# A change to a kernel

A Trainium2 kernel in raw Bass. Each change is traced through the code before it is run; then its result is given, and at the end why.

## The inputs

From the reference program:

~~~python
kernel_name = 'mk_gnn_preln_d1_gnn_r8_fece94'
_drawn_inputs = setup_inputs
def setup_inputs(seed: int=0):
    np.random.seed(seed)
    _w = jnp.asarray
    def _rec_inputs():
        import jax
        import jax.numpy as jnp
        _gk = jax.random.key(seed)
        x = -6.415e-05 + 1 * jax.random.normal(jax.random.fold_in(_gk, 1), (1250, 1024), jnp.float32)
        _s = jax.random.randint(jax.random.fold_in(_gk, 2), (20000,), 0, 1250, jnp.int32)
        _d = jax.random.randint(jax.random.fold_in(_gk, 3), (20000,), 0, 1250, jnp.int32)
        _loop = jnp.arange(1250, dtype=jnp.int32)
        src = jnp.concatenate([_s, _d, _loop])
        dst = jnp.concatenate([_d, _s, _loop])
        _o = jnp.argsort(dst, stable=True)
        src = src[_o]
        dst = dst[_o]
        return (x, src, dst)
    x, src, dst = _rec_inputs()
    def _L0_gnn_setup():
        import jax, jax.numpy as jnp
        import numpy as np
        N_NODES = 1250
        N_EDGES = 10000
        D = 1024
        def _sage_sum(h, src, dst, Ws, Wn, b):
            h_neigh = jax.ops.segment_sum(h[src], dst, num_segments=N_NODES)
            return h @ Ws + h_neigh @ Wn + b
        key = jax.random.key(seed)
        ks = jax.random.split(key, 8)
        s = 1.0 / np.sqrt(D)
        x = jax.random.normal(ks[0], (N_NODES, D), dtype=jnp.float32)
        edge_index = jax.random.randint(ks[1], (2, N_EDGES), 0, N_NODES, dtype=jnp.int32)
        Ws1 = jax.random.normal(ks[2], (D, D), dtype=jnp.float32) * s
        Wn1 = jax.random.normal(ks[3], (D, D), dtype=jnp.float32) * s
        b1 = jnp.zeros((D,), dtype=jnp.float32)
        Ws2 = jax.random.normal(ks[4], (D, D), dtype=jnp.float32) * s
        Wn2 = jax.random.normal(ks[5], (D, D), dtype=jnp.float32) * s
        b2 = jnp.zeros((D,), dtype=jnp.float32)
        return {'x': x, 'edge_index': edge_index, 'Ws1': Ws1, 'Wn1': Wn1, 'b1': b1, 'Ws2': Ws2, 'Wn2': Wn2, 'b2': b2}
    _L0_gnn_all = _L0_gnn_setup()
    _L0_gnn_in = {k: v for k, v in _L0_gnn_all.items() if k in ('Ws1', 'Wn1', 'b1', 'Ws2', 'Wn2', 'b2')}
    del _L0_gnn_all
    return {'x': x, 'src': src, 'dst': dst, 'L0_gnn_Ws1': _L0_gnn_in['Ws1'], 'L0_gnn_Wn1': _L0_gnn_in['Wn1'], 'L0_gnn_b1': _L0_gnn_in['b1'], 'L0_gnn_Ws2': _L0_gnn_in['Ws2'], 'L0_gnn_Wn2': _L0_gnn_in['Wn2'], 'L0_gnn_b2': _L0_gnn_in['b2']}
def setup_inputs(seed=0):
    import zlib
    import numpy as np
    out = dict(_drawn_inputs(seed))
    spreads = {'L0_gnn_b1': (0.0, 0.8), 'L0_gnn_b2': (0.0, 0.8)}
    factors = {}
    for name, (base, spread) in spreads.items():
        noise = np.random.default_rng([zlib.crc32(name.encode()), seed]).standard_normal(out[name].shape)
        drawn = base * np.exp(spread * noise) if base else spread * noise
        out[name] = jnp.asarray(drawn.astype(out[name].dtype))
    for name, factor in factors.items():
        out[name] = (out[name] * factor).astype(out[name].dtype)
    return out
~~~

## The kernel

This version passes the check below. Parts that the changes do not touch are left out, as marked.

~~~python
import concourse.bass as bass
from concourse import mybir
from contextlib import ExitStack
F32 = mybir.dt.float32
F32R = mybir.dt.float32r
F16 = mybir.dt.float16
I32 = mybir.dt.int32
ALU = mybir.AluOpType
ACT = mybir.ActivationFunctionType
P = 128
N = 1250
D = 1024
E = 41250
KF = D // P
NT = -(-N // P)
LAST = N - (NT - 1) * P
NPAD = NT * P
HALF = D // 2
HI, LO = 0, 1
PRODUCTS = ((HI, HI), (HI, LO), (LO, HI))
CH = ((0, 416), (416, 416), (832, 418))
WIN = 16
NW = NPAD // WIN
WPT = P // WIN
ROW = 5
ROWX = 16
EROWS = E // ROW
SAMPLE = 3
# ... lines 29 to 46 left out
KB = KF // 2
MB = NT // 2
ROWS2 = MB * P
LEFT = {1: ((0, 0), (1, 1), ALU.add), 2: ((1, 0), (1, 1), ALU.add), 3: ((0, 0),), 4: ((1, 1),),
        5: ((0, 0), (0, 1), ALU.add), 6: ((1, 0), (0, 0), ALU.subtract), 7: ((0, 1), (1, 1), ALU.subtract)}
RIGHT = {1: ((0, 0), (1, 1), ALU.add), 2: ((0, 0),), 3: ((0, 1), (1, 1), ALU.subtract), 4: ((1, 0), (0, 0), ALU.subtract),
         5: ((1, 1),), 6: ((0, 0), (0, 1), ALU.add), 7: ((1, 0), (1, 1), ALU.add)}
TARGETS = {1: ((0, 0, ALU.add), (1, 1, ALU.add)), 2: ((1, 0, ALU.add), (1, 1, ALU.subtract)),
           3: ((0, 1, ALU.add), (1, 1, ALU.add)), 4: ((0, 0, ALU.add), (1, 0, ALU.add)),
           5: ((0, 0, ALU.subtract), (0, 1, ALU.add)), 6: ((1, 1, ALU.add),), 7: ((0, 0, ALU.add),)}
SEQUENCE = (("s", 3), ("s", 6), ("y", 7), ("s", 7), ("y", 4), ("s", 4), ("y", 1), ("s", 1), ("y", 5), ("s", 5),
            ("y", 2), ("s", 2), ("y", 3), ("y", 6))
# ... lines 59 to 66 stand in the diff
    return sum(new_left(q) for q in range(p)) * KB - (not new_left(p)) * KB + k
def left_is_sum(p):
    return len(LEFT[SEQUENCE[p][1]]) == 3
def right_is_sum(p):
    return len(RIGHT[SEQUENCE[p][1]]) == 3
def left_sums(p):
# ... lines 73 to 80 stand in the diff
        blocks = [(what, row, col) for row, col, _ in TARGETS[m]]
        for i in range(MB):
            for row, col, op in TARGETS[m]:
                yield p, i, row, col, op, "ACT" if what == "y" and (what, row, col) not in seen else "DVE"
        seen.update(blocks)
def evicted(engine, g):
    return sum(e[5] == engine and e[0] * MB + e[1] <= g for e in evictions())
def writes_of(what, row, col, i):
    seen, found = {"ACT": 0, "DVE": 0}, []
    for p, j, r, c, _, engine in evictions():
        seen[engine] += 1
        if (SEQUENCE[p][0], r, c, j) == (what, row, col, i):
# ... lines 93 to 113 left out
def stage1_order():
    order, w = [], 0
    for n, slab in enumerate(slab_sequence()):
# ... lines 117 to 121 left out
def y1_ends():
    events = stage1_order()
    return {max(p for p, e in enumerate(events) if e[:2] == ("y1", i)): i for i in range(EARLY, 2 * NT)}
def sync_order():
    ends = y1_ends()
    yield ("windows", EARLY - 1)
    for p, event in enumerate(stage1_order()):
# ... lines 129 to 138 left out
def scalar_order():
    ends = y1_ends()
    slabs = [p for p, event in enumerate(stage1_order()) if event[:2] == ("y1", NT - 1)]
    for p, event in enumerate(stage1_order()):
# ... lines 143 to 146 left out
        if p - SLAB_LAG in slabs:
            yield ("slab", slabs.index(p - SLAB_LAG))
def vector_order():
    yield from (("hot", u) for u in range(HOT_AHEAD))
    slabs = [p for p, event in enumerate(stage1_order()) if event[:2] == ("y1", NT - 1)]
    for p, event in enumerate(stage1_order()):
        if event[0] == "count" and event[1] % 2 == 0 and event[1] // 2 + HOT_AHEAD < NS:
            yield ("hot", event[1] // 2 + HOT_AHEAD)
        if p - LO_LAG in slabs:
            yield ("slab", slabs.index(p - LO_LAG))
# ... lines 157 to 162 stand in the diff
        def at(name, shape, dt, offset):
            return nc.alloc_sbuf_tensor_at(name, shape, dt, offset=base + offset)
        def sem(name):
            return ctx.enter_context(nc.semaphore(name))
        AT0 = 2 * KF * NPAD * 4
        R0 = AT0 + NT * NPAD * 4
        W0 = R0 + 2 * HALF * 4 * NT
        HT = at("HT", [P, 2, KF, NPAD], F32R, 0)
        AT = at("AT", [P, NT, NPAD], F32R, AT0)
        xin = at("xin", [P, NT, D], F32, AT0)
        hbuf = at("hbuf", [P, 2, D], F32, AT0 + NT * D * 4)
        W = at("W", [P, KF, 2, HALF], F32R, W0)
        W_raw = at("W_raw", [P, KF, 2, HALF], F32, W0)
# ... lines 176 to 193 left out
        assert o <= W0, o - W0
# ... lines 195 to 201 left out
        zeros = at("zeros", [P, P], F16, o); o += up(P * 2)
        assert o <= HOT_END, o - HOT_END
        o = W0 + KF * 2 * HALF * 4
        y1_out = at("y1_out", [P, 2, HALF], F32, o); o += up(2 * HALF * 4)
        C0 = o
        h1T = at("h1T", [P, KF, NPAD], F32, R0)
        ST0 = W0 + 5 * 2 * HALF * 4
        W_st = at("W_st", [P, 2, KF, P], F32R, ST0)
        W_st_raw = at("W_st_raw", [P, 2, KF, P], F32, ST0)
        y_st = at("y_st", [P, 2, NT, P], F32R, ST0 + 2 * D * 4)
# ... lines 212 to 229 stand in the diff
        mv = at("mv", [P, 2, 2], F32, o); o += 32
        degree = at("degree", [P, NG], F32, o); o += up(NG * 4)
        check = at("check", [P, 1], F32, o); o += 32
        ones = at("ones", [P, 1], F32, o); o += 32
        ones_f16 = at("ones_f16", [P, 1], F16, o); o += 32
        norm = at("norm", [P, 2, 2], F32, o); o += 32
        unused = at("unused", [P, 8], F32, o); o += 32
        minus_half = at("minus_half", [P, 1], F32, o); o += 32
        flag_f = at("flag_f", [P, 1], F32, o); o += 32
        flag = at("flag", [1, 1], I32, o); o += 32
        assert base + o <= nc.sbuf_usable_end, (base + o, nc.sbuf_usable_end)
        PS = ctx.enter_context(nc.psum_tensor("PS", [P, 8, 512], F32))
        PSF = PS[:, :, :].rearrange("p b n -> p (b n)")
        edges_in = sem("edges_in"); consts_in = sem("consts_in"); b2_in = sem("b2_in")
        x_in_t = [sem(f"x_in_{t}") for t in range(NT)]; x_in_first = sem("x_in_first")
        setup = sem("setup"); pool_self = sem("pool_self"); dve_self = sem("dve_self"); act_self = sem("act_self")
        src_split = sem("src_split"); edges_cast = sem("edges_cast"); rows_saved = sem("rows_saved")
        sampled = sem("sampled"); counted = sem("counted"); row_found = sem("row_found")
        windows_in = [sem(f"windows_in_{a}") for a in range(NT)]
        clipped = sem("clipped"); rebased = sem("rebased")
        warm = sem("warm"); var_ready = sem("var_ready"); norm_self = sem("norm_self"); norm_ready = sem("norm_ready")
        h_ready = sem("h_ready"); h_turned = sem("h_turned"); ht_hi = sem("ht_hi"); ht_lo = sem("ht_lo")
        w_raw = [sem(f"w_raw_{k}") for k in range(KF)]
        w_hi = sem("w_hi"); w_lo = sem("w_lo"); w_used = sem("w_used")
        iotas = sem("iotas"); hot_ready = sem("hot_ready"); hot_free = sem("hot_free"); counts_saved = sem("counts_saved")
        y1_done = sem("y1_done"); y1_freed = sem("y1_freed"); y1_saved = [sem(f"y1_saved_{i}") for i in range(2)]
        check_ready = sem("check_ready"); check_summed = sem("check_summed"); flag_ready = sem("flag_ready")
        g_self = sem("g_self"); g_ready = sem("g_ready"); g_free = sem("g_free"); g_counts = sem("g_counts"); g_saved = sem("g_saved"); g_written = sem("g_written")
# ... lines 258 to 267 stand in the diff
        y2_hi = sem("y2_hi"); y2_lo = sem("y2_lo"); out_ready = sem("out_ready"); out_saved = sem("out_saved")
        BR1, Y1_BANKS = 6, 2
        COUNT_BANKS = (4, 5)
        ACH = ((0, 4), (4, 4), (8, 2))
        CHBANK = ((0, 1, 2), (3, 4, 5))
        def h1_block(row, col, k):
            return h1T[:, col * KB + k, row * ROWS2:(row + 1) * ROWS2]
        def result(what, row, col, i):
            return (s2 if what == "s" else y2)[:, row * MB + i, col * HALF:(col + 1) * HALF]
        def wait_step(engine, n):
            p, k = divmod(n, KB)
            if k == KB - 1:
                engine.wait_ge(tile_done, (p + 1) * MB)
            else:
                engine.wait_ge(step_done, p * (KB - 1) + k + 1)
        block = ctx.enter_context(nc.Block())
        @block.sync
        def _(sp):
# ... lines 286 to 290 left out
            def load_w(m, half, k):
                sp.dma_start(W_raw[:, k, LO, :],
                             m[k * P:(k + 1) * P, half * HALF:(half + 1) * HALF]).then_inc(w_raw[k], 16)
# ... lines 294 to 296 left out
            sp.dma_start(xin[:, 0, 0:HALF], x[0:P, 0:HALF]).then_inc(x_in_first, 16)
            sp.dma_start(xin[:, 0, HALF:D], x[0:P, HALF:D]).then_inc(x_in_t[0], 16)
# ... lines 299 to 321 left out
            def save_y1(i):
                (half, t), r = divmod(i, NT), rows_of(i % NT)
                sp.wait_ge(y1_freed, Y1_BANKS + i + 1)
                sp.dma_start(y1_dram[t * P:t * P + r, half * HALF:(half + 1) * HALF],
# ... lines 326 to 332 left out
            def load_w_st(j):
                sp.dma_start(W_st_raw[:, LO, :, :],
                             ws1[:, j * P:(j + 1) * P].rearrange("(k p) c -> p k c", p=P)).then_inc(wst_in, 16)
            for what, n in sync_order():
                if what == "slab":
                    slab_used(n)
                    load_w(wn1, 1, n)
                elif what == "w_st":
                    sp.wait_ge(w_used, KF - 1 + 2)
                    load_w_st(0)
                elif what == "windows":
                    load_windows(n)
                else:
                    save_y1(n)
            sp.wait_ge(flag_ready, 1)
            redo = sp.value_load(flag[0:1, 0:1], min_val=0, max_val=1)
            with sp.If(redo != 0):
                sp.wait_ge(counts_saved, NG)
# ... lines 351 to 360 stand in the diff
                    sp.wait_ge(h1_done, j)
                sp.dma_start(y_st_raw[:, LO, 0:NT - 1, :],
# ... lines 363 to 404 stand in the diff
                        load_x(0, t)
            for half in range(2):
                for t in range(NT):
                    r = rows_of(t)
                    sp.wait_ge(out_ready, half * NT + t + 1)
                    sp.dma_start(out[t * P:t * P + r, half * HALF:(half + 1) * HALF],
                                 s2[:r, t, half * HALF:(half + 1) * HALF]).then_inc(out_saved, 16)
            sp.wait_ge(out_saved, 2 * NT * 16)
        @block.gpsimd
        def _(pool):
# ... lines 415 to 429 left out
            def w_low(n, k):
                pool.wait_ge(w_hi, n + 1)
                nc.gpsimd.tensor_tensor(W[:, k, LO, :], W_raw[:, k, LO, :], W[:, k, HI, :].bitcast(F32),
                                        ALU.subtract).then_inc(w_lo, 1)
# ... lines 434 to 458 left out
            for a in range(NT):
                pool.wait_ge(windows_in[a], WPT * 16)
                rows = window_edges[:, a * WPT:(a + 1) * WPT, :]
                place = rows[:, :, 2 * ROW:3 * ROW]
                def in_pairs(field):
                    return rows[:, :, field * ROW:(field + 1) * ROW].rearrange("p (u e) i -> p u e i", e=2)
                def pairs(tile):
                    return tile[:, a * SPW:(a + 1) * SPW, :, :].rearrange("p u i e -> p u e i")
                nc.gpsimd.tensor_copy(pairs(pair_m), in_pairs(0))
                nc.gpsimd.tensor_tensor(place, place, win_start[:, a * WPT:(a + 1) * WPT].unsqueeze(2).to_broadcast([P, WPT, ROW]),
                                        ALU.subtract).then_inc(clipped, 1)
                pool.wait_ge(clipped, 2 * a + 1)
# ... lines 471 to 505 stand in the diff
        def _(act):
            def w_high(n, k):
                act.wait_ge(w_raw[k], 16 * (n // KF + 1))
                nc.scalar.activation(W[:, k, HI, :], W_raw[:, k, LO, :], ACT.Copy).then_inc(w_hi, 1)
            def save_y1(i):
                r = rows_of(i % NT)
                act.wait_ge(y1_done, i + 1)
                if i >= 2:
                    act.wait_ge(y1_saved[i % 2], 16 * (i // 2))
                nc.scalar.activation(y1_out[:r, i % 2, :], PS[:r, BR1 + i % Y1_BANKS, :], ACT.Copy).then_inc(y1_freed, 1)
            def transposed_high(t):
                r, b = rows_of(t), 2 * (t % 2)
                act.wait_ge(h_turned, t + 1)
                nc.scalar.activation(HT[:, HI, :, t * P:t * P + r],
                                     PSF[:, b * 512:b * 512 + D].rearrange("p (k c) -> p k c", k=KF)[:, :, 0:r],
                                     ACT.Copy).then_inc(ht_hi, 1)
# ... lines 522 to 548 left out
            def w_st_high(j):
                act.wait_ge(wst_in, 16 * j + 16)
                nc.scalar.activation(W_st[:, HI, :, :], W_st_raw[:, LO, :, :], ACT.Copy).then_inc(wst_hi, 1)
            def save_counts(g):
                n = min(GROUP, NW - g * GROUP)
                act.wait_ge(hot_free, 2 * HOT + g * GROUP + n)
                nc.scalar.activation(
                    AT[:, :, g * GROUP * WIN:(g * GROUP + n) * WIN].rearrange("p c (w d) -> p c w d", w=n),
                    PS[:, COUNT_BANKS[g % 2], 0:n * NCOL].rearrange("p (w c d) -> p c w d", w=n, c=NT),
                    ACT.Copy, accum_out=degree[:, g:g + 1]).then_inc(counts_saved, 1)
            for what, n in scalar_order():
                if what == "slab":
                    w_high(KF + n, n)
                elif what == "count":
                    save_counts(n)
                else:
                    if n == 2 * NT - 1:
                        w_st_high(0)
                    save_y1(n)
            act.wait_ge(flag_ready, 1)
            redo = act.value_load(flag[0:1, 0:1], min_val=0, max_val=1)
            with act.If(redo != 0):
                for t in range(NT):
                    act.wait_ge(g_counts, t + 1)
                    if t:
# ... lines 574 to 582 stand in the diff
                nc.scalar.activation(y_st[:LAST, HI, NT - 1, :], y_st_raw[:LAST, LO, NT - 1, :], ACT.Copy).then_inc(yst_hi, 1)
            def h1_save(j, parity):
                act.wait_ge(h1_done, j + 1)
                for c, (o_, w_) in enumerate(CH):
                    nc.scalar.activation(h1T[:, bass.ds(j, 1), o_:o_ + w_], PS[:, CHBANK[parity][c], 0:w_].unsqueeze(1),
# ... lines 588 to 599 stand in the diff
                        g = p * MB + i
                        act.wait_ge(tile_done, g + 1)
                        if (row, col) == (1, 1):
                            act.wait_ge(x2_biased[0], NT)
                        nc.scalar.activation(result("y", row, col, i), PS[:, BANKS2[g % 8], :], ACT.Copy).then_inc(act_evicted, 1)
            def y2_split_high(half, t):
                r = rows_of(t)
                act.wait_ge(left_summed, left_sums(10 if half == 0 else len(SEQUENCE) - 1))
                act.wait_ge(dve_evicted, writes_of("y", t // MB, half, t % MB)[-1][2])
# ... lines 609 to 614 stand in the diff
                    h1_save(KF - 1, 1)
                if new_left(p):
                    if left_is_sum(p):
                        act.wait_ge(left_summed, left_sums(p) - KB + k + 1)
                        whole = left_sum[:, k, LO, :]
                    else:
                        if n >= KB:
                            wait_step(act, n - KB)
# ... lines 623 to 633 stand in the diff
                    y2_split_high(0, n - 11 * KB)
            evict(len(SEQUENCE) - 1)
            for t in range(NT):
                y2_split_high(1, t)
        @block.vector
        def _(dve):
            count = [0]
            def chain(ins):
                ins.then_inc(dve_self, 1)
                count[0] += 1
                dve.wait_ge(dve_self, count[0])
            def statistics(t):
                r = rows_of(t)
                if t == 0:
                    dve.wait_ge(x_in_first, 16)
                    nc.vector.bn_stats(stats[:r, t % 2, 0, :], xin[:r, t, 0:HALF])
# ... lines 650 to 652 left out
                if t:
                    nc.vector.bn_stats(stats[:r, t % 2, 0, :], xin[:r, t, 0:HALF])
                chain(nc.vector.bn_stats(stats[:r, t % 2, 1, :], xin[:r, t, HALF:D]))
                chain(nc.vector.bn_aggr(mv[:r, t % 2, :], stats[:r, t % 2, :, :].rearrange("p a b -> p (a b)")))
                nc.vector.tensor_scalar(mv[:r, t % 2, 1:2], mv[:r, t % 2, 1:2], EPS, None, ALU.add)
                nc.vector.tensor_scalar(mv[:r, t % 2, 0:1], mv[:r, t % 2, 0:1], -1.0, None, ALU.mult).then_inc(var_ready, 1)
            def low_of_h(t):
                r, b = rows_of(t), 2 * (t % 2)
                dve.wait_ge(ht_hi, t + 1)
                nc.vector.tensor_tensor(
                    HT[:, LO, :, t * P:t * P + r],
                    PSF[:, b * 512:b * 512 + D].rearrange("p (k c) -> p k c", k=KF)[:, :, 0:r],
                    HT[:, HI, :, t * P:t * P + r].bitcast(F32), ALU.subtract).then_inc(ht_lo, 1)
            def cast_edges():
# ... lines 667 to 670 left out
                def column(part):
                    return edge_f16[:, :, part * ROW:(part + 1) * ROW]
# ... lines 673 to 678 left out
            def sample_edges():
                dve.wait_ge(edges_cast, 1)
                dve.wait_ge(setup, 3)
                first = edge_f16[:, :, 2 * ROW:2 * ROW + 1].rearrange("p (q s) o -> p q (s o)", s=SAMPLE)[:, :, 0:1]
                nc.vector.tensor_tensor(samples[:, :, :], win_start[:EP, :].unsqueeze(1).to_broadcast([EP, NSAMP, NW]),
                                        first.to_broadcast([EP, NSAMP, NW]), ALU.is_gt).then_inc(sampled, 1)
            def find_rows():
                dve.wait_ge(counted, 1)
                chain(nc.vector.tensor_scalar(row_f[:, :], PS[0:1, 5, 0:NW], float(SAMPLE), float(-SAMPLE), ALU.mult, ALU.add))
# ... lines 688 to 711 left out
            def w_low(n, k):
                dve.wait_ge(w_hi, n + 1)
                nc.vector.tensor_tensor(W[:, k, LO, :], W_raw[:, k, LO, :], W[:, k, HI, :].bitcast(F32),
                                        ALU.subtract).then_inc(w_lo, 1)
            for what, n in vector_order():
                if what == "hot":
# ... lines 718 to 729 left out
            with dve.If(redo != 0):
                nc.vector.tensor_copy(edges[:, :, :, :].rearrange("p r a c -> p r (a c)"), edge_f16[:, :, 0:3 * ROW])
                for c in range(NT):
                    nc.vector.tensor_scalar(any_iota[:, c, :], iota_m[:, :, 0], float(c * ANY * KEY), None, ALU.add).then_inc(g_self, 1)
                nc.vector.memset(zeros[:, :], 0.0).then_inc(g_free, 2)
                dve.wait_ge(g_self, NT)
                for t in range(NT):
                    if t:
                        dve.wait_ge(g_ready, t * EPP)
                    nc.vector.tensor_scalar(any_key[:, :, :], edges[:, :, 2, :], float(-t * P), -1.0, ALU.add, ALU.max).then_inc(g_self, 1)
                    dve.wait_ge(g_self, NT + 3 * t + 1)
                    nc.vector.tensor_scalar(any_key[:, :, :], any_key[:, :, :], float(P), None, ALU.min).then_inc(g_self, 1)
                    dve.wait_ge(g_self, NT + 3 * t + 2)
                    nc.vector.scalar_tensor_tensor(any_key[:, :, :], edges[:, :, 1, :], float(ANY), any_key[:, :, :],
                                                   ALU.mult, ALU.add).then_inc(g_self, 1)
                    dve.wait_ge(g_self, NT + 3 * t + 3)
                    with dve.Fori(0, RPP // 2) as pair:
                        for q in range(2 * ROW):
                            odd, i = divmod(q, ROW)
                            dve.wait_ge(g_free, pair * (2 * ROW) + (t * EPP + q + 1))
                            nc.vector.tensor_scalar(any_m[:EP, q % 2, :], iota_m[:EP, :, 0],
# ... lines 751 to 770 stand in the diff
                for q, i, row, col, op, engine in evictions():
                    if q == p and engine == "DVE":
                        g, t = p * MB + i, row * MB + i
                        r = rows_of(t) if what == "s" else P
                        earlier = [w for w in writes_of(what, row, col, i) if w[0] < p]
                        if earlier:
                            dve.wait_ge(dve_evicted if earlier[-1][1] == "DVE" else act_evicted, earlier[-1][2])
                        else:
                            dve.wait_ge(x2_biased[col], t + 1)
                        dve.wait_ge(tile_done, g + 1)
                        dve.wait_ge(act_evicted, evicted("ACT", g))
                        c = result(what, row, col, i)[:r, :]
                        nc.vector.tensor_tensor(c, c, PS[:r, BANKS2[g % 8], :], op).then_inc(dve_evicted, 1)
                        done[0] += 1
            def y2_split_low(half, t):
                r, c = rows_of(t), slice(half * HALF, (half + 1) * HALF)
                dve.wait_ge(y2_hi, half * NT + t + 1)
                nc.vector.tensor_tensor(y2_low[:r, t, c], y2[:r, t, c], y2_high[:r, 1 - half, t, :].bitcast(F32),
# ... lines 789 to 795 stand in the diff
                    dve.wait_ge(left_hi, left_number(p, k) + 1)
# ... lines 797 to 805 stand in the diff
                    y2_split_low(0, n - 11 * KB)
            evict(len(SEQUENCE) - 1)
            for t in range(NT):
                y2_split_low(1, t)
            for half in range(2):
                for t in range(NT):
                    g, r = PARTIALS + half * NT + t, rows_of(t)
                    c = s2[:r, t, half * HALF:(half + 1) * HALF]
                    dve.wait_ge(dve_evicted, done[0])
                    dve.wait_ge(tile_done, g + 1)
                    nc.vector.tensor_tensor(c, c, PS[:r, BANKS2[g % 8], :], ALU.add).then_inc(out_ready, 1)
        @block.tensor
        def _(pe):
            def count_window(w):
                g, col, (u, e) = group_of(w), w % GROUP * NCOL, divmod(w, 2)
# ... lines 821 to 823 left out
                for i in range(ROW):
                    ins = nc.tensor.matmul(PS[:, COUNT_BANKS[g % 2], col:col + NCOL], hot_m[:, u % HOT, i, :, e],
                                           hot_n[:, u % HOT, i, :, e], start=i == 0, stop=i == ROW - 1)
                ins.then_inc(hot_free, 1)
            def slab_products(bank, t, k, first, last):
                r = rows_of(t)
                for m, (a, b) in enumerate(PRODUCTS):
                    ins = nc.tensor.matmul(PS[:r, bank, :], HT[:, a, k, t * P:t * P + r], W[:, k, b, :],
                                           start=first and m == 0, stop=last and m == 2)
                return ins
            def y1_products(i, k, first, last):
                (half, t), bank = divmod(i, NT), BR1 + i % Y1_BANKS
                if first:
                    pe.wait_ge(y1_freed, i + 1)
                    pe.wait_ge(ht_lo, t + 1)
                if t == 0:
                    pe.wait_ge(w_lo, half * KF + k + 1)
                ins = slab_products(bank, t, k, first, last)
                if last:
                    ins.then_inc(y1_done, 1)
                elif t == NT - 1:
# ... lines 845 to 870 left out
            for what, *rest in stage1_order():
                n, step = (rest + [None])[0], rest[1:]
                if what == "y1":
                    i, k = n, step[0]
                    y1_products(i, k, k == first_slab(i), k == last_slab(i))
                elif what == "count":
# ... lines 877 to 882 left out
            with pe.If(redo != 0):
                for t in range(NT):
# ... lines 885 to 887 left out
                    for bank, (c, n) in enumerate(ACH):
                        nc.tensor.matmul(PS[:, bank, 0:n * P], zeros[:EP, :], any_n[:EP, 0, c * P:(c + n) * P], start=True, stop=False)
                    with pe.Fori(0, RPP // 2) as pair:
                        for q in range(2 * ROW):
                            pe.wait_ge(g_ready, pair * (2 * ROW) + (t * EPP + q + 1))
                            for bank, (c, n) in enumerate(ACH):
# ... lines 894 to 896 left out
                    for bank, (c, n) in enumerate(ACH):
# ... lines 898 to 901 left out
            def feature_tile(j, parity, dt):
                banks = CHBANK[parity]
                pe.wait_ge(h1_freed, j * 3 + 1)
                pe.wait_ge(wst_lo, j + 1)
                for k in range(KF):
                    for m, (a, b) in enumerate(PRODUCTS):
                        for c, (o_, w_) in enumerate(CH):
# ... lines 909 to 912 left out
                for s in range(NT):
                    r = rows_of(s)
                    for part in (HI, LO):
                        for c, (o_, w_) in enumerate(CH):
                            ins = nc.tensor.matmul(PS[:, banks[c], 0:w_], y_st[:r, part, s, :].bitcast(dt),
                                                   AT[:r, s, o_:o_ + w_].bitcast(dt),
                                                   start=False, stop=s == NT - 1 and part == LO)
                ins.then_inc(h1_done, 1)
            def bank_free(g):
                if g < 8:
                    if g >= 2:
                        pe.wait_ge(h1_freed, 1 + 3 + 3 * (KF if BANKS2[g] > 2 else KF - 1))
                elif g - 8 < PARTIALS:
                    pe.wait_ge(act_evicted, evicted("ACT", g - 8))
                    pe.wait_ge(dve_evicted, evicted("DVE", g - 8))
                else:
                    pe.wait_ge(out_ready, g - 8 - PARTIALS + 1)
# ... lines 930 to 936 stand in the diff
                            bank_free(g)
                        for j, (a, b) in enumerate(PRODUCTS):
                            ins = nc.tensor.matmul(PS[:, BANKS2[g % 8], :], left[:, k, a, i * P:(i + 1) * P], right[:, KB - 1 - k, b, :],
                                                   start=k == 0 and j == 0, stop=k == KB - 1 and j == 2)
                        if k == KB - 1:
                            ins.then_inc(tile_done, 1)
                    if k < KB - 1:
                        ins.then_inc(step_done, 1)
            def neighbours(half, t, dt):
                g = PARTIALS + half * NT + t
                bank_free(g)
                for s in range(NT):
                    r = rows_of(s)
                    if t == 0:
                        pe.wait_ge(y2_lo, half * NT + s + 1)
                    for part in (HI, LO):
                        y = y2_high[:r, 1 - half, s, :] if part == HI else y2_low[:r, s, half * HALF:(half + 1) * HALF]
                        ins = nc.tensor.matmul(PS[:rows_of(t), BANKS2[g % 8], :],
                                               AT[:r, s, t * P:t * P + rows_of(t)].bitcast(dt), y.bitcast(dt),
                                               start=s == 0 and part == HI, stop=s == NT - 1 and part == LO)
                ins.then_inc(tile_done, 1)
            for want, dt in ((0, F32R), (1, F32)):
                with pe.If(redo == want):
                    with pe.Fori(0, KF // 2) as q:
                        for parity in range(2):
                            feature_tile(q * 2 + parity, parity, dt)
                    for p in range(len(SEQUENCE)):
                        partial_products(p)
                    for half in range(2):
                        for t in range(NT):
                            neighbours(half, t, dt)
def kernel(x, src, dst, L0_gnn_Ws1, L0_gnn_Wn1, L0_gnn_b1, L0_gnn_Ws2, L0_gnn_Wn2, L0_gnn_b2):
# ... lines 969 to 973 left out
    for name, a in (("x", x), ("src", src), ("dst", dst), ("ws1", L0_gnn_Ws1), ("wn1", L0_gnn_Wn1), ("b1", L0_gnn_b1),
                    ("ws2", L0_gnn_Ws2), ("wn2", L0_gnn_Wn2), ("b2", L0_gnn_b2)):
        a = np.ascontiguousarray(a)
        arrays[name + "_in"] = a
        args.append(nc.dram_tensor(name + "_in", a.shape, mybir.dt.from_np(a.dtype), kind="ExternalInput").ap())
    args.append(nc.dram_tensor("out_0", (N, D), F32, kind="ExternalOutput").ap())
# ... lines 980 to 982 left out
~~~

## The check

Each version is built for the chip and then run in the instruction-level simulator with its race detector on. The run must end, and the outputs must be finite and agree with the reference within bounds. A version can fail by a data race, a semaphore race, a deadlock, NaN or inf, wrong values, a read of memory that it has not written, or a refusal by the build. The simulator fills memory that was never written with NaN and refuses most reads of bytes that still belong to an earlier tile. The race detector takes semaphore waits and drains, with what follows from them, as order. Queue order serves between TensorE's matmuls and transposes, except in the row-tile case below; on another engine it does not order a compute instruction's write after an earlier compute instruction's read, whatever the distance. It also counts as data races, when nothing orders them, two engines on one PSUM bank and 32-partition quadrant, reads included; two matmuls from different row tiles of one tiling mode into one bank and quadrant; and two Pool instructions in which different Q7 cores both read or both write the same 16 partitions, the cores being counted from each operand's start partition. A wait on an engine's compute instruction covers its earlier compute instructions. Most reads of SBUF or PSUM bytes last written under another tensor's name are refused, padding included.

## Change 1, to the kernel above

~~~diff
--- before.py
+++ after.py
@@ -59,8 +59,8 @@
 STEPS = len(SEQUENCE) * KB
 PARTIALS = len(SEQUENCE) * MB
 BANKS2 = (6, 7, 0, 1, 2, 3, 4, 5)
-RAW_SLOTS = 3
-EARLY_RAW = KB
+PREP = 5
+PER_TILE = (3, 4)
 def new_left(p):
     return p == 0 or SEQUENCE[p - 1][1] != SEQUENCE[p][1]
 def left_number(p, k):
@@ -73,8 +73,11 @@
     return sum(KB for q in range(p + 1) if new_left(q) and left_is_sum(q))
 def right_sums(n):
     return sum(right_is_sum(q // KB) for q in range(n))
-def right_copies(n):
-    return sum(not right_is_sum(q // KB) for q in range(n % KB, n + 1, KB))
+def sum_steps():
+    return [n for n in range(STEPS) if right_is_sum(n // KB)]
+def prepared(j, part):
+    first = j * sum(PER_TILE) + part * PER_TILE[0]
+    return range(first, min(first + PER_TILE[part], len(sum_steps())))
 def evictions():
     seen = set()
     for p, (what, m) in enumerate(SEQUENCE):
@@ -157,6 +160,7 @@
 def gnn_kernel(nc, x, src, dst, ws1, wn1, b1, ws2, wn2, b2, out):
     edge_rows = nc.dram_tensor("edge_rows", (EROWS + P + 3, ROWX), F16, kind="Internal").ap()
     y1_dram = nc.dram_tensor("y1_dram", (N, D), F32, kind="Internal").ap()
+    sums_dram = nc.dram_tensor("sums_dram", (len(sum_steps()), P, 2, HALF), F32, kind="Internal").ap()
     ctx = ExitStack()
     with ctx:
         base = up(nc.sbuf_base)
@@ -212,18 +216,16 @@
         y_st_raw = at("y_st_raw", [P, 2, NT, P], F32, ST0 + 2 * D * 4)
         left = at("left", [P, KB, 2, ROWS2], F32R, W0)
         left_sum = at("left_sum", [P, KB, 2, ROWS2], F32, W0)
-        o = ST0
-        raw = at("raw", [P, RAW_SLOTS, 2, HALF], F32, o); o += RAW_SLOTS * 2 * HALF * 4
+        prep = at("prep", [P, PREP, 2, HALF], F32R, W0)
+        prep_raw = at("prep_raw", [P, PREP, 2, HALF], F32, W0)
+        b2_sb = at("b2_sb", [P, 2, HALF], F32, ST0)
         right = at("right", [P, KB, 2, HALF], F32R, ST0 + 2 * D * 4 + 2 * NPAD * 4 - 2 * HALF * 4)
         right_sum = at("right_sum", [P, KB, 2, HALF], F32, ST0 + 2 * D * 4 + 2 * NPAD * 4 - 2 * HALF * 4)
-        assert o <= ST0 + 2 * D * 4 + 2 * NPAD * 4 - 2 * HALF * 4
         o = ST0 + 2 * D * 4 + 2 * NPAD * 4 + (KB - 1) * 2 * HALF * 4
         s2 = at("s2", [P, NT, D], F32, 0)
         y2 = at("y2", [P, NT, D], F32, NT * D * 4)
         y2_low = at("y2_low", [P, NT, D], F32R, NT * D * 4)
         y2_high = at("y2_high", [P, 2, NT, HALF], F32R, R0)
-        raw_early = at("raw_early", [P, EARLY_RAW, 2, HALF], F32, NT * D * 4)
-        b2_sb = at("b2_sb", [P, 2, 2, HALF], F32, NT * D * 4 + (NT - 2) * D * 4)
         assert 2 * NT * D <= 2 * KF * NPAD
         b1_sb = at("b1_sb", [P, KF], F32, o); o += up(KF * 4)
         stats = at("stats", [P, 2, 2, 6], F32, o); o += up(2 * 2 * 6 * 4)
@@ -258,10 +260,11 @@
         wst_in = sem("wst_in"); wst_hi = sem("wst_hi"); wst_lo = sem("wst_lo"); wst_used = sem("wst_used")
         yst_in = sem("yst_in"); yst_hi = sem("yst_hi"); yst_lo = sem("yst_lo")
         h1_done = sem("h1_done"); h1_freed = sem("h1_freed"); h1_padded = sem("h1_padded")
-        raw_early_in = [sem(f"raw_early_in_{k}") for k in range(EARLY_RAW)]; raw_in = [sem(f"raw_in_{i}") for i in range(RAW_SLOTS)]
+        prep_in = [sem(f"prep_in_{i}") for i in range(PREP)]; prep_stored = [sem(f"prep_stored_{i}") for i in range(PREP)]
+        prep_summed = sem("prep_summed"); prep_hi = sem("prep_hi"); prep_lo = sem("prep_lo")
         right_in = [sem(f"right_in_{k}") for k in range(KB)]
         left_summed = sem("left_summed"); left_hi = sem("left_hi"); left_lo = sem("left_lo")
-        right_summed = sem("right_summed"); right_hi = sem("right_hi"); right_lo = sem("right_lo")
+        right_hi = sem("right_hi"); right_lo = sem("right_lo")
         step_done = sem("step_done"); tile_done = sem("tile_done")
         act_evicted = sem("act_evicted"); dve_evicted = sem("dve_evicted")
         x2_in = [sem(f"x2_in_{half}") for half in range(2)]; x2_biased = [sem(f"x2_biased_{half}") for half in range(2)]
@@ -351,10 +354,27 @@
                 for t in range(NT):
                     sp.wait_ge(g_saved, t + 1)
                     sp.dma_start(AT[:, :, t * P:(t + 1) * P].bitcast(F32), any_cols[:, :, :]).then_inc(g_written, 16)
+            def quarter(n, which, to):
+                what, m = SEQUENCE[n // KB]
+                row, col = RIGHT[m][which]
+                return sp.dma_start(to, (ws2 if what == "s" else wn2)[row * HALF + n % KB * P:row * HALF + (n % KB + 1) * P,
+                                                                      col * HALF:(col + 1) * HALF])
+            def prepare(i):
+                if i < len(sum_steps()):
+                    if i >= PREP:
+                        sp.wait_ge(prep_stored[i % PREP], 16 * (i // PREP))
+                    for which in range(2):
+                        quarter(sum_steps()[i], which, prep_raw[:, i % PREP, 1 - which, :]).then_inc(prep_in[i % PREP], 16)
+                if i >= PREP - 1:
+                    e = i - (PREP - 1)
+                    sp.wait_ge(prep_lo, e + 1)
+                    sp.dma_start(sums_dram[e, :, :, :], prep_raw[:, e % PREP, :, :]).then_inc(prep_stored[e % PREP], 16)
             for j in range(KF):
                 if j:
                     sp.wait_ge(wst_used, j)
                     load_w_st(j)
+                    for i in prepared(j - 1, 1):
+                        prepare(i)
                 sp.wait_ge(y1_saved[0], NT * 16)
                 sp.wait_ge(y1_saved[1], NT * 16)
                 if j:
@@ -363,42 +383,34 @@
                              y1_dram[0:(NT - 1) * P, j * P:(j + 1) * P].rearrange("(s p) c -> p s c", p=P)).then_inc(yst_in, 16)
                 sp.dma_start(y_st_raw[:LAST, LO, NT - 1, :],
                              y1_dram[(NT - 1) * P:N, j * P:(j + 1) * P]).then_inc(yst_in, 16)
-            def quarter(n, which, to):
-                what, m = SEQUENCE[n // KB]
-                row, col = RIGHT[m][which]
-                return sp.dma_start(to, (ws2 if what == "s" else wn2)[row * HALF + n % KB * P:row * HALF + (n % KB + 1) * P,
-                                                                      col * HALF:(col + 1) * HALF])
+                for i in prepared(j, 0):
+                    prepare(i)
+                if j == KF - 2:
+                    for i in range(PREP - 1):
+                        prepare(len(sum_steps()) + i)
             def load_right(n):
+                if n >= KB:
+                    wait_step(sp, n - KB)
+                elif n == KB - 1:
+                    sp.wait_ge(h1_done, KF)
                 if right_is_sum(n // KB):
-                    r = right_sums(n)
-                    if r < EARLY_RAW:
-                        for which in range(2):
-                            quarter(n, which, raw_early[:, r, which, :]).then_inc(raw_early_in[r], 16)
-                    else:
-                        if r >= EARLY_RAW + RAW_SLOTS:
-                            sp.wait_ge(right_summed, r - RAW_SLOTS + 1)
-                        elif r == EARLY_RAW + RAW_SLOTS - 1:
-                            sp.wait_ge(h1_done, KF)
-                        for which in range(2):
-                            quarter(n, which, raw[:, (r - EARLY_RAW) % RAW_SLOTS, which, :]).then_inc(
-                                raw_in[(r - EARLY_RAW) % RAW_SLOTS], 16)
+                    sp.dma_start(right_sum[:, KB - 1 - n % KB, :, :], sums_dram[right_sums(n), :, :, :]).then_inc(right_in[n % KB], 16)
                 else:
-                    wait_step(sp, n - KB)
                     quarter(n, 0, right_sum[:, KB - 1 - n % KB, LO, :]).then_inc(right_in[n % KB], 16)
             def load_x(half, t):
                 r = rows_of(t)
                 sp.dma_start(s2[:r, t, half * HALF:(half + 1) * HALF],
                              x[t * P:t * P + r, half * HALF:(half + 1) * HALF]).then_inc(x2_in[half], 16)
+            for i in range(PREP):
+                sp.wait_ge(prep_stored[i], 16 * (len(sum_steps()) // PREP))
+            for n in range(KB - 1):
+                load_right(n)
             sp.wait_ge(wst_used, KF)
-            for n in range(EARLY_RAW):
-                load_right(n)
             for half in (1, 0):
-                sp.dma_start(b2_sb[:, half, 1, :], b2[half * HALF:(half + 1) * HALF].partition_broadcast(P)).then_inc(b2_in, 16)
-            for n in range(EARLY_RAW, EARLY_RAW + RAW_SLOTS - 1):
-                load_right(n)
+                sp.dma_start(b2_sb[:, half, :], b2[half * HALF:(half + 1) * HALF].partition_broadcast(P)).then_inc(b2_in, 16)
             for t in range(NT):
                 load_x(1, t)
-            for n in range(EARLY_RAW + RAW_SLOTS - 1, STEPS):
+            for n in range(KB - 1, STEPS):
                 load_right(n)
                 if n == 2 * KB - 1:
                     for t in range(NT):
@@ -471,35 +483,26 @@
                 nc.gpsimd.tensor_scalar(place, place, -1.0, float(WIN), ALU.max, ALU.min).then_inc(clipped, 1)
                 pool.wait_ge(clipped, 2 * a + 2)
                 nc.gpsimd.tensor_tensor(pairs(pair_key), in_pairs(1), in_pairs(2), ALU.add).then_inc(rebased, 1)
+            for i, n in enumerate(sum_steps()):
+                pool.wait_ge(prep_in[i % PREP], 32 * (i // PREP + 1))
+                nc.gpsimd.tensor_tensor(prep_raw[:, i % PREP, LO, :], prep_raw[:, i % PREP, LO, :], prep_raw[:, i % PREP, HI, :],
+                                        RIGHT[SEQUENCE[n // KB][1]][2]).then_inc(prep_summed, 1)
             pool.wait_ge(h1_done, 1)
             nc.gpsimd.memset(h1T[:, :, N:NPAD], 0.0).then_inc(h1_padded, 1)
             def add_bias(t):
                 r = rows_of(t)
                 pool.wait_ge(b2_in, 32)
                 pool.wait_ge(x2_in[0], 16 * NT)
-                nc.gpsimd.tensor_tensor(s2[:r, t, 0:HALF], s2[:r, t, 0:HALF], b2_sb[:r, 0, 1, :],
+                nc.gpsimd.tensor_tensor(s2[:r, t, 0:HALF], s2[:r, t, 0:HALF], b2_sb[:r, 0, :],
                                         ALU.add).then_inc(x2_biased[0], 1)
             pool.wait_ge(h1_padded, 1)
             for n in range(STEPS):
                 (p, k), m = divmod(n, KB), SEQUENCE[n // KB][1]
-                if n >= KB and (right_is_sum(p) or new_left(p) and left_is_sum(p)):
+                if new_left(p) and left_is_sum(p):
                     wait_step(pool, n - KB)
-                if new_left(p) and left_is_sum(p):
                     a, b, op = LEFT[m]
                     pool.wait_ge(h1_freed, 1 + 3 + 3 * (KB if a[1] == b[1] == 0 else KF))
                     nc.gpsimd.tensor_tensor(left_sum[:, k, LO, :], h1_block(*a, k), h1_block(*b, k), op).then_inc(left_summed, 1)
-                if right_is_sum(p):
-                    r = right_sums(n)
-                    if r < EARLY_RAW:
-                        pool.wait_ge(raw_early_in[r], 32)
-                        if r == KB - 1:
-                            pool.wait_ge(h1_done, KF)
-                        pair = raw_early[:, r, :, :]
-                    else:
-                        pool.wait_ge(raw_in[(r - EARLY_RAW) % RAW_SLOTS], 32 * ((r - EARLY_RAW) // RAW_SLOTS + 1))
-                        pair = raw[:, (r - EARLY_RAW) % RAW_SLOTS, :, :]
-                    nc.gpsimd.tensor_tensor(right_sum[:, KB - 1 - k, LO, :], pair[:, 0, :], pair[:, 1, :],
-                                            RIGHT[m][2]).then_inc(right_summed, 1)
                 if 3 * KB <= n < 3 * KB + NT:
                     add_bias(n - 3 * KB)
         @block.scalar
@@ -574,9 +577,6 @@
                         act.wait_ge(g_written, 16 * t)
                     nc.scalar.activation(any_cols[:, :, :], PSF[:, 0:NT * P].rearrange("p (c d) -> p c d", c=NT),
                                          ACT.Copy).then_inc(g_saved, 1)
-            def stationary_high(j):
-                w_st_high(j)
-                y_st_high(j)
             def y_st_high(j):
                 act.wait_ge(yst_in, 32 * j + 32)
                 nc.scalar.activation(y_st[:, HI, 0:NT - 1, :], y_st_raw[:, LO, 0:NT - 1, :], ACT.Copy).then_inc(yst_hi, 1)
@@ -588,12 +588,17 @@
                                          ACT.Identity, bias=b1_sb[:, bass.ds(j, 1)]).then_inc(h1_freed, 1)
             act.wait_ge(consts_in, 16)
             y_st_high(0)
-            with act.Fori(0, KF // 2 - 1) as q:
-                for parity in range(2):
-                    stationary_high(2 * q + parity + 1)
-                    h1_save(2 * q + parity, parity)
-            stationary_high(KF - 1)
-            h1_save(KF - 2, 0)
+            def prepare_high(i):
+                act.wait_ge(prep_summed, i + 1)
+                nc.scalar.activation(prep[:, i % PREP, HI, :], prep_raw[:, i % PREP, LO, :], ACT.Copy).then_inc(prep_hi, 1)
+            for j in range(KF - 1):
+                w_st_high(j + 1)
+                for i in prepared(j, 0):
+                    prepare_high(i)
+                y_st_high(j + 1)
+                h1_save(j, j % 2)
+                for i in prepared(j, 1):
+                    prepare_high(i)
             def evict(p):
                 for q, i, row, col, _, engine in evictions():
                     if q == p and engine == "ACT":
@@ -609,6 +614,8 @@
                 nc.scalar.activation(y2_high[:r, 1 - half, t, :], y2[:r, t, half * HALF:(half + 1) * HALF],
                                      ACT.Copy).then_inc(y2_hi, 1)
             act.wait_ge(h1_padded, 1)
+            for i in range(PREP):
+                act.wait_ge(prep_stored[i], 16 * (len(sum_steps()) // PREP))
             for n in range(STEPS):
                 (p, k), m = divmod(n, KB), SEQUENCE[n // KB][1]
                 if n == KB:
@@ -623,11 +630,9 @@
                         act.wait_ge(h1_freed, 1 + 3 + 3 * (KF if n >= KB else KB))
                         whole = h1_block(*LEFT[m][0], k)
                     nc.scalar.activation(left[:, k, HI, :], whole, ACT.Copy).then_inc(left_hi, 1)
-                if right_is_sum(p):
-                    act.wait_ge(right_summed, right_sums(n) + 1)
-                else:
-                    act.wait_ge(right_in[k], 16 * right_copies(n))
-                nc.scalar.activation(right[:, KB - 1 - k, HI, :], right_sum[:, KB - 1 - k, LO, :], ACT.Copy).then_inc(right_hi, 1)
+                if not right_is_sum(p):
+                    act.wait_ge(right_in[k], 16 * (p + 1))
+                    nc.scalar.activation(right[:, KB - 1 - k, HI, :], right_sum[:, KB - 1 - k, LO, :], ACT.Copy).then_inc(right_hi, 1)
                 if k == 2 and n >= KB:
                     evict(p - 1)
                 if 11 * KB <= n < 11 * KB + NT:
@@ -751,20 +756,30 @@
                                                     edges[:, bass.ds(pair * 2 + odd, 1), 0, i], None, ALU.is_equal)
                             nc.vector.tensor_scalar(any_n[:EP, q % 2, :], any_iota[:EP, :, :].rearrange("p c d -> p (c d)"),
                                                     any_key[:, bass.ds(pair * 2 + odd, 1), i], None, ALU.is_equal).then_inc(g_ready, 1)
-            with dve.Fori(0, KF) as j:
+            def prepare_low(i):
+                dve.wait_ge(prep_hi, i + 1)
+                nc.vector.tensor_tensor(prep[:, i % PREP, LO, :], prep_raw[:, i % PREP, LO, :], prep[:, i % PREP, HI, :].bitcast(F32),
+                                        ALU.subtract).then_inc(prep_lo, 1)
+            for j in range(KF):
                 dve.wait_ge(wst_hi, j + 1)
                 nc.vector.tensor_tensor(W_st[:, LO, :, :], W_st_raw[:, LO, :, :], W_st[:, HI, :, :].bitcast(F32),
                                         ALU.subtract).then_inc(wst_lo, 1)
+                if j:
+                    for i in prepared(j - 1, 0):
+                        prepare_low(i)
                 dve.wait_ge(yst_hi, 2 * j + 2)
                 nc.vector.tensor_tensor(y_st[:, LO, 0:NT - 1, :], y_st_raw[:, LO, 0:NT - 1, :],
                                         y_st[:, HI, 0:NT - 1, :].bitcast(F32), ALU.subtract).then_inc(yst_lo, 1)
                 nc.vector.tensor_tensor(y_st[:LAST, LO, NT - 1, :], y_st_raw[:LAST, LO, NT - 1, :],
                                         y_st[:LAST, HI, NT - 1, :].bitcast(F32), ALU.subtract).then_inc(yst_lo, 1)
+                if j:
+                    for i in prepared(j - 1, 1):
+                        prepare_low(i)
             def add_bias(t):
                 r = rows_of(t)
                 dve.wait_ge(b2_in, 32)
                 dve.wait_ge(x2_in[1], 16 * NT)
-                nc.vector.tensor_tensor(s2[:r, t, HALF:D], s2[:r, t, HALF:D], b2_sb[:r, 1, 1, :], ALU.add).then_inc(x2_biased[1], 1)
+                nc.vector.tensor_tensor(s2[:r, t, HALF:D], s2[:r, t, HALF:D], b2_sb[:r, 1, :], ALU.add).then_inc(x2_biased[1], 1)
             done = [0]
             def evict(p):
                 what = SEQUENCE[p][0]
@@ -789,7 +804,7 @@
                                         ALU.subtract).then_inc(y2_lo, 1)
             for n in range(STEPS):
                 (p, k), m = divmod(n, KB), SEQUENCE[n // KB][1]
-                if n == KB - 1:
+                if n == KB:
                     for t in range(NT):
                         add_bias(t)
                 if new_left(p):
@@ -797,9 +812,10 @@
                     whole = left_sum[:, k, LO, :] if left_is_sum(p) else h1_block(*LEFT[m][0], k)
                     nc.vector.tensor_tensor(left[:, k, LO, :], whole, left[:, k, HI, :].bitcast(F32),
                                             ALU.subtract).then_inc(left_lo, 1)
-                dve.wait_ge(right_hi, n + 1)
-                nc.vector.tensor_tensor(right[:, KB - 1 - k, LO, :], right_sum[:, KB - 1 - k, LO, :], right[:, KB - 1 - k, HI, :].bitcast(F32),
-                                        ALU.subtract).then_inc(right_lo, 1)
+                if not right_is_sum(p):
+                    dve.wait_ge(right_hi, n - right_sums(n) + 1)
+                    nc.vector.tensor_tensor(right[:, KB - 1 - k, LO, :], right_sum[:, KB - 1 - k, LO, :],
+                                            right[:, KB - 1 - k, HI, :].bitcast(F32), ALU.subtract).then_inc(right_lo, 1)
                 if k == 2 and n >= KB:
                     evict(p - 1)
                 if 11 * KB <= n < 11 * KB + NT:
@@ -930,7 +946,10 @@
             def partial_products(p):
                 for k in range(KB):
                     pe.wait_ge(left_lo, left_number(p, k) + 1)
-                    pe.wait_ge(right_lo, p * KB + k + 1)
+                    if right_is_sum(p):
+                        pe.wait_ge(right_in[k], 16 * (p + 1))
+                    else:
+                        pe.wait_ge(right_lo, p * KB + k - right_sums(p * KB) + 1)
                     for i in range(MB):
                         g = p * MB + i
                         if k == 0:
~~~

### Trace

1. Hunks in order.
- Constants: PREP = 5 and PER_TILE = (3, 4) replace RAW_SLOTS and EARLY_RAW.
- `sum_steps`, `prepared` replace `right_copies`.
- `sums_dram` is a new DRAM tensor.
- SBUF: `prep`/`prep_raw` at W0, `b2_sb` moves to ST0, `raw` and `raw_early` go.
- Semaphores: `prep_in`, `prep_stored`, `prep_summed`, `prep_hi`, `prep_lo` come; `right_summed` goes.
- SP: `prepare` is interleaved with the W_st and y_st loads; `load_right` reads `sums_dram`.
- Pool: 40 sums come before the `h1T` memset; the right sums leave the step loop.
- ACT: the Fori is unrolled, with `prepare_high`; right HI is written only for products that are not sums.
- DVE: the same with `prepare_low`; the bias moves from n == KB - 1 to n == KB.
- PE: sum products wait on `right_in` instead of `right_lo`.

2. Counts. KF = 8, KB = 4, NT = 10. RIGHT is a sum for m = 1, 3, 4, 6, 7, so the products are p = 0..7, 12, 13: ten products, 40 steps, eight uses of each of five slots. `prepared(0, 0)` is 0..2, `(0, 1)` is 3..6, `(5, 0)` is 35..37, `(5, 1)` is 38, 39, and later ranges are empty. All 40 appear once, and the final wait 16 * 8 = 128 per slot is met exactly.

3. Addresses. AT0 = 81920, R0 = 133120, W0 = 174080, ST0 = 194560. `prep` takes 5 * 4096 = 20480 bytes, W0 to ST0 exactly, the bytes of `left` and of W slots 0..4. `W_st` is 194560..202752, `y_st` is 202752..212992, `right` is 208896..225280. `b2_sb` is 4096 bytes at ST0, inside old W_st. Nothing exceeds its place.

4. Can the first prep load overwrite W while PE reads it? At j = 0 SP waits `y1_saved[0]` and `y1_saved[1]` at 160. These follow `y1_freed` and `y1_done` of all 20 tiles, hence every W read. The redo buffers' places are partly left out and cannot be checked here.

5. Can the interleaving deadlock? First trip: SP issues y_st(0) and prepares 0..2. At j = 1 it waits `wst_used` 1, loads W_st(1), then runs prepare 3..6. `prepare(6)` needs `prep_lo` 3. ACT runs `w_st_high(1)`, then highs 0..2; DVE at j = 1 passes `wst_hi` 2 and runs lows 0..2 before waiting on y_st(1). So 3 is reached before y_st(1) is loaded.
After y_st(1), prepares 7..9 need `prep_lo` 4..6. ACT has 3..6 after `h1_save(0)`, DVE has them after its y_st(1) lows. `prepare(13)` at j = 2 needs `prep_lo` 10, entry 9, in `prepared(1, 0)`, done after `w_st_high(2)`, whose load was already issued.
Last trip with prepares, j = 6: prepares 38, 39 need 35 and 36; then 40..43 need 37..40, and entries 38, 39 follow y_st(6) on ACT and DVE. No cycle is left.

6. Slot reuse and order. `prepare(i)` for i >= 5 waits `prep_stored[i % 5]` at 16 * (i // 5). Entry i-5 was stored in `prepare(i - 1)`, so its store was issued first. The loads post 32 per use and Pool waits 32 * (i // 5 + 1), full counts, as the Trainium skill's page on DMA bandwidth and descriptors requires. Pool puts LO op HI in LO with which = 0 in LO, so the subtractions keep their order. ACT overwrites HI only after `prep_summed`, and DVE follows `prep_hi`. No data race among these.

7. Later order. `left` over `prep`: ACT waits all `prep_stored` before its step loop; p = 0 has no left sum, and Pool's first at p = 1 follows `wait_step`, so PE, `right_in` and SP's prep_stored waits. Right slots 3, 2, 1 lie at 212992 and above; slot 0 meets `y_st`, and n = 3 waits `h1_done` 8. `right_in[k]` gets 16 per product, so 16 * (p + 1) is exact. At p = 8, `right_lo` is expected at k + 1, since right_sums(32) = 32, and DVE's `right_hi` at n = 32 is 1. Counters agree.
The late Pool memset is closed by `act.wait_ge(h1_padded, 1)`. `b2_sb` is loaded after `wst_used` 8.

8. Under which name are the prep bytes written before each read? Loads write `prep_raw[:, i % PREP, 1 - which, :]`, Pool reads and writes `prep_raw`: same name. ACT reads `prep_raw` LO and writes `prep[:, i % PREP, HI, :]`. DVE reads `prep_raw` LO (Pool's) and `prep` HI through `.bitcast(F32)`, and writes `prep[:, i % PREP, LO, :]`. Up to here each read matches its last writer.
Then SP stores: `sp.dma_start(sums_dram[e, :, :, :], prep_raw[:, e % PREP, :, :])`, after `sp.wait_ge(prep_lo, e + 1)`. Both halves of that slot were last written under `prep`, yet the read goes by `prep_raw`, a separate `at(...)` allocation on the same bytes. The check refuses most reads of bytes last written under another tensor's name. The first such store is in `prepare(4)`, e = 0, during j = 1.

9. Does the kernel's printed code read across names elsewhere? The W path reads `W_raw` LO and takes HI as `W[:, k, HI, :].bitcast(F32)`; PE reads `W`. `W_st`, `y_st`, `left_sum` and `left` behave alike. `y2_low` is written over `y2` and PE reads `y2_low`. Every printed alias is read under its writer's name, so nothing there shows that the refusal spares aliases of one address.

10. The same fault again: `load_right` writes `right_sum[:, KB - 1 - n % KB, :, :]` for sums, and PE at p = 0 reads `right[:, KB - 1 - k, b, :]` waiting only on `right_in[k]`. Before the change ACT and DVE wrote those halves under `right`; those writes are gone for sums. The values would be right, the name is not.

11. Weighing. Timing, counters, space and arithmetic close. Two accesses cross names on every schedule; the first met is the store of entry 0 from `prep_raw` after `prep` was written, ahead of PE's read of `right`. The forecast is a refused read of bytes belonging to another tensor. The remaining doubt is whether the two names on one exact address are told apart.

Verdict before the run: it reads memory that it has not written, or goes out of bounds (chance of passing: 17 in 100).

### Result

The version read memory that it had not written, or went out of bounds.

~~~text
RuntimeError: Attempt to read data for sbuf tensor prep_raw_87 (id: 44) accessed memory that's potentially conflicting with
  - prep_86 (line 168, 
~~~

## Trying a fix

Step 8 found this fault: `prep_raw_87` is the name the store into `sums_dram` reads, and `prep_86` the name of its last writer; the message is cut after that. Step 10's twin, `right_sum` loaded and `right` read, is mended too. Float32 views keep the DMAs free of casts.

~~~diff
--- before.py
+++ after.py
@@ -369,5 +369,5 @@
                     e = i - (PREP - 1)
                     sp.wait_ge(prep_lo, e + 1)
-                    sp.dma_start(sums_dram[e, :, :, :], prep_raw[:, e % PREP, :, :]).then_inc(prep_stored[e % PREP], 16)
+                    sp.dma_start(sums_dram[e, :, :, :], prep[:, e % PREP, :, :].bitcast(F32)).then_inc(prep_stored[e % PREP], 16)
             for j in range(KF):
                 if j:
@@ -395,5 +395,5 @@
                     sp.wait_ge(h1_done, KF)
                 if right_is_sum(n // KB):
-                    sp.dma_start(right_sum[:, KB - 1 - n % KB, :, :], sums_dram[right_sums(n), :, :, :]).then_inc(right_in[n % KB], 16)
+                    sp.dma_start(right[:, KB - 1 - n % KB, :, :].bitcast(F32), sums_dram[right_sums(n), :, :, :]).then_inc(right_in[n % KB], 16)
                 else:
                     quarter(n, 0, right_sum[:, KB - 1 - n % KB, LO, :]).then_inc(right_in[n % KB], 16)
~~~

The store now reads `prep`, the name under which ACT and DVE wrote both halves, and the load writes `right`, which PE reads. Products without a right sum keep `right_sum` for load and split. Bytes, waits and counts stay as traced. The new risk is that the build may object to a float32r matmul on data that a DMA wrote through a float32 view; an unseen conflict in left-out lines is also possible. Both weigh less than the closed fault. Chance of passing: 77 in 100.

The patched version passed the check.

The pass confirms both renamed accesses together and shows that the build accepts float32r matmuls on `right` filled through a float32 view; the second hunk was not tested alone, and the patched version was not run on a chip. The patch only quiets the check: both names of each pair cover the same bytes, and every transfer, count and wait stays. It gives up nothing, and the printed code shows no further place.

## Why change 1 failed

The rule is the check's own: most reads of bytes last written under another name are refused. Before the change no printed DMA stored a split buffer, and ACT and DVE wrote `right`, which PE read. Each pair shares address and shape, and `prep_lo` orders the store, so only the checker objects. The `.bitcast(F32)` on `right` matters too: by the Trainium skill's DMA page a float32r destination always casts, which only GpSimd's queue can do.

The trace in hindsight. Step 8 decided it, by following the writer of each half of a slot by name up to the store. The result settles the doubt of step 11: names on one address are told apart. Step 10's second crossing is absent from the patched version, though no run met it alone. The pass also supports steps 5 to 7, whose waits the patched version keeps. Step 4 left the redo buffers open on unprinted lines.

To carry over. When a change adds, removes or redirects a read or a write, by DMA or by an engine, of bytes that more than one tensor name covers, check which name wrote each byte last, padding included, and read it under that name. For a plain DMA on the SP or ACT queue from an internal DRAM tensor, as here from `sums_dram`, also view a float32r destination as float32.
